# A change to a kernel

A Trainium2 kernel in Tile. Each change is traced through the code before it is run; then its result is given, and at the end why.

## The inputs

From the reference program:

~~~python
kernel_name = 'mk_xattn_ffn_d2_seqx_r4_2a03cb'
~~~

The reference program's inputs, by name, type and shape:

~~~text
x: float32 [4, 512, 512]
ctx_2048: float32 [4, 1024, 512]
mask_BxS2_bk0: bool [4, 1024]
L0_xattn_decay: float32 []
L0_xattn_W_in: float32 [512, 512]
L0_xattn_b_in: float32 [512]
L0_xattn_W_out: float32 [512, 512]
L0_xattn_b_out: float32 [512]
L0_xattn_gamma: float32 [512]
L0_xattn_beta: float32 [512]
L0_ffn_SU_ug: float32 [512]
L0_ffn_SU_dp: float32 [2048]
L0_ffn_Wscale_ug: float32 [4096]
L0_ffn_Wscale_dp: float32 [512]
L0_ffn_W_up: float32 [2048, 512]
L0_ffn_W_gate: float32 [2048, 512]
L0_ffn_W_down: float32 [512, 2048]
L1_ffn_gate_kernel: float32 [512, 32]
L1_ffn_gate_proj: float32 [32, 512, 192]
L1_ffn_up_proj: float32 [32, 512, 192]
L1_ffn_down_proj: float32 [32, 192, 512]
~~~

## The kernel

This version passes the check below. Parts that the changes do not touch are left out, as marked.

~~~python
import math
from contextlib import ExitStack
import concourse.bass as bass
import concourse.tile as tile
from concourse import mybir
from concourse.masks import make_identity, make_upper_triangular
from concourse._compat import with_exitstack
F32 = mybir.dt.float32
I32 = mybir.dt.int32
U8 = mybir.dt.uint8
AF = mybir.ActivationFunctionType
ALU = mybir.AluOpType
AX = mybir.AxisListType
PSUM = bass.MemoryType.PSUM
DRAM = bass.MemoryType.DRAM
P = 128
EPS = 1e-5
NEG = 1e30
TOP_K = 8
EARLY = 6
ER = 2
CUT = 11
FIXED = (
# ... lines 24 to 28 left out
SPARE = 1024
LW = 16
def most_extra(tokens: int, experts: int) -> int:
    pairs, least = tokens * TOP_K, min(t * q for t, q in FIXED)
    return max(
        min(m * -(-(tokens - least) // P), (pairs - m * least + m * (P - 1)) // P)
        for m in range(1, experts + 1)
    )
@with_exitstack
def kernel_body(
# ... lines 39 to 57 left out
    w_down_t: bass.AP,
    router: bass.AP,
    w_gu: bass.AP,
    w_dn: bass.AP,
    hadamard: bass.AP,
    out: bass.AP,
):
    nc = tc.nc
    B, S, D = x.shape
    M = cn.shape[1]
    FF = w_up_t.shape[1]
    E, MI, _ = w_dn.shape
    NT = B * S
    NTT = NT // P
    TPB = S // P
    DC = D // P
    MC = M // P
    FC = FF // P
    NX = most_extra(NT, E)
    LS = NT + 272
    BL = P * SPARE // LW
    IL = -(-(E * LS + P) // BL) * BL
    XW = D + E
    xf = x.rearrange("b s d -> (b s) d")
    of = out.rearrange("b s d -> (b s) d")
    const = ctx.enter_context(tc.tile_pool(name="const", bufs=1))
    small = ctx.enter_context(tc.tile_pool(name="small", bufs=8))
    big = ctx.enter_context(tc.tile_pool(name="big", bufs=1))
    layers = ctx.enter_context(ExitStack())
    lay = layers.enter_context(tc.tile_pool(name="lay", bufs=1))
    dram = ctx.enter_context(tc.tile_pool(name="dram", bufs=1, space=DRAM))
    xn_d = dram.tile([NT + SPARE, XW], F32, name="xn_d")
    xa_d = dram.tile([CUT * P + P, XW], F32, name="xa_d")
    il_d = dram.tile([IL, LW], I32, name="il_d")
    xe_d = dram.tile([1, NX], I32, name="xe_d")
    xi_d = dram.tile([P, NX], I32, name="xi_d")
    hot_d = dram.tile([NX, E], F32, name="hot_d")
    ident = const.tile([P, P], F32, name="ident")
    make_identity(nc, ident)
    ones = const.tile([P, P], F32, name="ones")
    nc.vector.memset(ones, 1.0)
    eps_t = const.tile([P, 1], F32, name="eps_t")
    nc.vector.memset(eps_t, EPS)
    x_sb = lay.tile([P, NTT, D], F32, name="x_sb")
    def blank_rows():
        room = x_sb[:, NTT - TPB :, :].rearrange("p t d -> p (t d)")
        zeros = room[:, :XW]
        nc.gpsimd.memset(zeros, 0.0)
        fill = room[:, SPARE : 2 * SPARE].bitcast(I32)
        some = SPARE // P
        nc.gpsimd.iota(
            fill.rearrange("p (n f w) -> p n f w", f=some, w=LW),
            pattern=[[0, SPARE // LW // some], [1, some], [0, LW]],
            base=NT,
            channel_multiplier=some,
        )
        for i in range(SPARE // P):
# ... lines 115 to 121 left out
    def load_x(b):
        return nc.sync.dma_start(
            out=x_sb[:, b * TPB : (b + 1) * TPB, :],
            in_=xf[b * S : (b + 1) * S, :].rearrange("(c p) d -> p c d", p=P),
        )
    def ln_stats(src):
        st = small.tile([P, 6], F32, tag="st", name="st")
        nc.vector.bn_stats(st, src)
        mv = small.tile([P, 2], F32, tag="mv", name="mv")
        nc.vector.bn_aggr(mv, st)
        sd = small.tile([P, 1], F32, tag="sd", name="sd")
        nc.scalar.activation(sd, mv[:, 1:2], AF.Sqrt, bias=eps_t)
        rstd = small.tile([P, 1], F32, tag="rstd", name="rstd")
        nc.vector.reciprocal(rstd, sd)
        nmr = small.tile([P, 1], F32, tag="nmr", name="nmr")
# ... lines 137 to 140 left out
    def normalize(dst, src):
        _, rstd, nmr = ln_stats(src)
        nc.scalar.activation(dst, src, AF.Identity, bias=nmr, scale=rstd)
    def transpose_to(ps_pool, src, dst):
        n = src.shape[1] // P
        ps = ps_pool.tile([P, 512], F32, tag="tr", name="tr")
        for c in range(n):
            nc.tensor.transpose(
                ps[:, c * P : (c + 1) * P], src[:, c * P : (c + 1) * P], ident
            )
        nc.scalar.copy(dst, ps[:, : n * P].rearrange("p (c t) -> p c t", t=P))
    with tc.tile_pool(name="ffw", bufs=1) as ffw, tc.tile_pool(
        name="fwork", bufs=2
    ) as fwork, tc.tile_pool(name="fh", bufs=4) as fh, tc.tile_pool(
        name="ps_dn", bufs=1, space=PSUM
    ) as ps_dn:
        zero = ctx.enter_context(ExitStack())
        f0 = zero.enter_context(tc.tile_pool(name="f0", bufs=1))
        ps_gu = zero.enter_context(tc.tile_pool(name="ps_gu", bufs=3, space=PSUM))
        ps_t0 = zero.enter_context(tc.tile_pool(name="ps_t0", bufs=1, space=PSUM))
        HS, HB = S // 2, TPB // 2
        def wide(i, n, w):
            return big.tile([P, n, w], F32, tag=f"big{i}", name=f"big{i}")
# ... lines 164 to 168 left out
        kp = ffw.tile([1, 1], F32, name="kp")
        nc.scalar.dma_start(out=kp, in_=decay)
        load_x(0)
        def load_cn(dst, b, c0, n):
            nc.sync.dma_start(
                out=dst,
                in_=cn[b, c0 * P : (c0 + n) * P, :].rearrange("(c p) d -> p c d", p=P),
            )
        def load_square(dst, w):
            nc.sync.dma_start(out=dst, in_=w.rearrange("(c p) e -> p c e", p=P))
# ... lines 179 to 184 left out
        b_in_t = f0.tile([B - 1, D], F32, name="b_in_t")
        nc.sync.dma_start(out=b_in_t, in_=b_in.partition_broadcast(B - 1))
        b_out_t = f0.tile([P, D], F32, name="b_out_t")
        nc.sync.dma_start(out=b_out_t, in_=b_out.partition_broadcast(P))
        gamma_t = ffw.tile([P, D], F32, name="gamma_t")
        nc.sync.dma_start(out=gamma_t, in_=gamma.partition_broadcast(P))
        su_t = ffw.tile([P, D], F32, name="su_t")
        nc.sync.dma_start(out=su_t, in_=su_ug.partition_broadcast(P))
        sud_t = ffw.tile([P, FC], F32, name="sud_t")
        nc.sync.dma_start(out=sud_t, in_=su_dp)
        wsu_t = ffw.tile([P, 2 * FC], F32, name="wsu_t")
        nc.sync.dma_start(out=wsu_t, in_=ws_ug)
        wgu = ffw.tile([P, 2, DC, FF], F32, name="wgu")
        wgt, wup = wgu[:, 0, :, :], wgu[:, 1, :, :]
        wdn = ffw.tile([P, FC, D], F32, name="wdn")
# ... lines 200 to 211 left out
        wsd_t = ffw.tile([P, D], F32, name="wsd_t")
        nc.sync.dma_start(out=wsd_t, in_=ws_dp.partition_broadcast(P))
        def rstd_of(sd):
            rstd = small.tile([P, 1], F32, tag="rstd", name="rstd")
            nc.vector.reciprocal(rstd, sd)
            return rstd
        def stats(src):
            st = small.tile([P, 6], F32, tag="st", name="st")
            nc.vector.bn_stats(st, src)
            mv = small.tile([P, 2], F32, tag="mv", name="mv")
            nc.vector.bn_aggr(mv, st)
            sd = small.tile([P, 1], F32, tag="sd", name="sd")
            nc.scalar.activation(sd, mv[:, 1:2], AF.Sqrt, bias=eps_t)
            return mv, sd
        def scaled(dst, src, mv, sd):
            rstd = rstd_of(sd)
            nmr = small.tile([P, 1], F32, tag="nmr", name="nmr")
            nc.vector.scalar_tensor_tensor(
                out=nmr, in0=mv[:, 0:1], scalar=-1.0, in1=rstd, op0=ALU.mult, op1=ALU.mult
            )
            nc.scalar.activation(dst, src, AF.Identity, bias=nmr, scale=rstd)
        xts, xhs, summ = {}, {}, {}
        def normal_rows(b, ts, ys, got=None):
            if got is None:
                got = {i: stats(x_sb[:, b * TPB + i, :]) for i in ts}
            for i in ts:
                xt = x_sb[:, b * TPB + i, :]
                scaled(ys[i], xt, *got[i])
                nc.gpsimd.tensor_add(xt, xt, beta_t)
        def rows_of(b, ts, ys, mul=None, ps_t=None):
            xs = {i: x_sb[:, b * TPB + i, :] for i in ts}
# ... lines 243 to 259 left out
            for i in ts:
                yield "DVE", 0.4, True, 1.0
                zs[i] = fwork.tile([P, D], F32, tag="z", name="z")
                scaled(zs[i], xs[i], *got[i])
            for i in ts:
                yield "DVE", 2.4, True, 0.3
                (mul or nc.gpsimd.tensor_mul)(zs[i], zs[i], su_t)
                s = fwork.tile([P, D], F32, tag="s", name="s", bufs=1)
                r = fwork.tile([P, D], F32, tag="r", name="r", bufs=1)
# ... lines 269 to 273 left out
        def half_transform(z, s, r):
            zv = z.rearrange("p (h l c) -> p h l c", h=2, l=2)
            sv = s.rearrange("p (h l c) -> p h l c", h=2, l=2)
            nc.vector.tensor_add(sv[:, :, 0, :], zv[:, :, 0, :], zv[:, :, 1, :])
            nc.vector.tensor_sub(sv[:, :, 1, :], zv[:, :, 0, :], zv[:, :, 1, :])
            H = D // 2
            nc.vector.tensor_add(r[:, :H], s[:, :H], s[:, H:])
            nc.vector.tensor_sub(r[:, H:], s[:, :H], s[:, H:])
        def prep_had(b, cols, ps_h=None):
            if b not in xhs:
                xhs[b] = wide(b % 2, DC, S)
            for c in range(DC):
                ps = (ps_h or ps_gu).tile([P, 512], F32, tag="gu", name="gu")
                n = cols.stop - cols.start
                nc.tensor.matmul(ps[:, :n], had, xts[b][:, c, cols], start=True, stop=True)
                nc.scalar.copy(xhs[b][:, c, cols], ps[:, :n])
        def gate_up(b, fc, cols, h, between=lambda: None):
            n = cols.stop - cols.start
            fs = bass.ts(fc, P)
            g = ps_gu.tile([P, 512], F32, tag="gu", name="gu")
            u = ps_gu.tile([P, 512], F32, tag="gu", name="gu")
# ... lines 295 to 302 left out
            sg = f0.tile([P, S], F32, tag="sg", name="sg", bufs=2)
# ... lines 304 to 310 left out
        def accumulators():
            return [
                ps_dn.tile([P, 512], F32, tag=f"dn{i}", name=f"dn{i}") for i in range(TPB)
            ]
        def down(acc, h, fc):
            for i, ps in enumerate(acc):
                nc.tensor.matmul(
                    ps[:, :D], h[:, i * P : (i + 1) * P], wdn[:, fc, :],
                    start=(fc == 0), stop=(fc == FC - 1),
                )
        def finish_rows(b, acc):
            for i, ps in enumerate(acc):
                xt = x_sb[:, b * TPB + i, :]
                y = fwork.tile([P, D], F32, tag="y", name="y")
                nc.vector.tensor_mul(y, ps[:, :D], wsd_t)
                nc.gpsimd.tensor_add(xt, xt, y)
        def prep_summary(b, ps_t=None):
            ps = (ps_t or ps_t0).tile([P, 512], F32, tag="tr", name="tr")
            nc.tensor.matmul(ps[:, :D], pick[:, b - 1, :], summary, start=True, stop=True)
            summ[b] = fwork.tile([P, D], F32, tag="summ", name="summ", bufs=1)
            nc.vector.tensor_copy(summ[b], ps[:, :D])
        class spread:
            def tile(*_, tag, name, n=iter(range(TPB))):
                return ps_dn.tile([P, 512], F32, tag=f"dn{next(n)}", name="tr")
        def to_columns(ps, row, n, rhs):
            w = rhs.shape[-1]
            for c in range(DC):
                nc.tensor.matmul(
                    ps[:, c * w : (c + 1) * w], row[:n, c * P : (c + 1) * P], rhs,
                    start=True, stop=True,
                )
        def product(ps, cols, wt):
            for c in range(DC):
                nc.tensor.matmul(
                    ps, cols[:, c, :], wt[:, c, :], start=(c == 0), stop=(c == DC - 1)
                )
        def with_b_in(dst, ps, n):
            nc.vector.scalar_tensor_tensor(
                out=dst, in0=b_in_t[:n, :], scalar=wbar[:n, :], in1=ps,
                op0=ALU.mult, op1=ALU.add,
            )
        HF = FC // 2
        tws = {}
        def block(b, k, t):
            return xhs[b][:, 2 * k : 2 * k + 2, t * HS : (t + 1) * HS]
        def block_sums(b):
            if b in tws:
                return
            tw = wide((b + 1) % 2, 4, S).rearrange("p i (k s) -> p i k s", s=HS)
            ts = [tw[:, i] for i in range(4)]
            nc.vector.tensor_sub(ts[0], block(b, 0, 1), block(b, 0, 0))
            nc.vector.tensor_sub(ts[2], block(b, 1, 1), block(b, 0, 1))
            nc.vector.tensor_sub(ts[1], block(b, 1, 1), ts[0])
            nc.vector.tensor_sub(ts[3], block(b, 1, 0), ts[1])
            tws[b] = ts
        sums = [None] * 4
        def weight(j, r, k):
            fs = bass.ts(r * HF + j, P)
            return wgu[:, :, 2 * k : 2 * k + 2, fs]
        def weight_sum(i, j):
            new = ffw.tile([P, 2, 2, P], F32, tag=f"s{i}", name=f"s{i}")
            op, a, c = (
                (nc.vector.tensor_add, weight(j, 1, 0), weight(j, 1, 1)),
                (nc.vector.tensor_sub, sums[0], weight(j, 0, 0)),
                (nc.vector.tensor_sub, weight(j, 0, 0), weight(j, 1, 0)),
                (nc.vector.tensor_sub, weight(j, 0, 1), sums[1]),
            )[i]
            op(new, a, c)
            sums[i] = new
        engines = {mybir.EngineType.PE, mybir.EngineType.DVE, mybir.EngineType.Activation}
        with tc.manual_schedule(engines=engines):
            nc.scalar.activation(kp, kp, AF.Sigmoid)
            beta_t = ffw.tile([P, D], F32, name="beta_t")
            nc.scalar.dma_start(out=beta_t, in_=beta.partition_broadcast(P))
            had = ffw.tile([P, P], F32, name="had")
# ... lines 386 to 389 left out
            while n < M:
# ... lines 391 to 396 left out
                if n < M:
                    k2 = small.tile([1, 1], F32, tag="k2", name="k2")
                    nc.vector.tensor_mul(k2, kp, kp)
                    kp = k2
            wps = ps_t0.tile([P, 512], F32, tag="tr", name="tr")
# ... lines 402 to 407 left out
            wcol = ffw.tile([P, MC], F32, name="wcol")
            nc.vector.tensor_copy(wcol, wps[:, :MC])
            wsum = small.tile([P, 1], F32, tag="wsum", name="wsum")
            nc.vector.reduce_sum(wsum, wcol, AX.X)
            got.update({i: stats(x_sb[:, i, :]) for i in range(2, TPB)})
            cps = ps_t0.tile([P, 512], F32, tag="tr", name="tr")
# ... lines 414 to 419 left out
            wbps = ps_gu.tile([P, 512], F32, tag="gu", name="gu")
            nc.tensor.matmul(wbps[:, 0:1], ones, wsum, start=True, stop=True)
            wbar = ffw.tile([P, 1], F32, name="wbar")
            nc.vector.tensor_copy(wbar, wbps[:, 0:1])
            row = fwork.tile([1, D], F32, tag="s", name="s", bufs=1)
            nc.vector.tensor_copy(row, cps[0:1, :D])
            cols = ps_t0.tile([P, 512], F32, tag="tr", name="tr")
            to_columns(cols, row, 1, ones[0:1, 0:1])
            csum = small.tile([P, DC, 1], F32, tag="csum", name="csum", bufs=1)
            nc.vector.tensor_copy(csum, cols[:, :DC].unsqueeze(2))
            sps = ps_gu.tile([P, 512], F32, tag="gu", name="gu")
            product(sps[0:1, :D], csum, win0)
            row = fwork.tile([1, D], F32, tag="r", name="r", bufs=1)
            with_b_in(row, sps[0:1, :D], 1)
            cols = ps_t0.tile([P, 512], F32, tag="tr", name="tr")
            to_columns(cols, row, 1, ones[0:1, :])
            stb = fwork.tile([P, DC, P], F32, tag="z", name="z")
            nc.vector.tensor_copy(stb, cols[:, : DC * P].rearrange("p (c m) -> p c m", m=P))
            sps = ps_gu.tile([P, 512], F32, tag="gu", name="gu")
            product(sps[:, :D], stb, room)
            summ[0] = fwork.tile([P, D], F32, tag="summ", name="summ", bufs=1)
            nc.vector.tensor_add(summ[0], sps[:, :D], b_out_t)
            def fold(cs):
                for c in cs:
                    ps = ps_gu.tile([P, 512], F32, tag="gu", name="gu")
                    nc.tensor.matmul(ps[:, :D], had, wdn[:, c, :], start=True, stop=True)
                    nc.scalar.copy(wdn[:, c, :], ps[:, :D])
# ... lines 447 to 457 left out
            pick = ffw.tile([B - 1, B - 1, P], F32, name="pick")
            one_of = f0.tile([P, B - 1, B - 1], F32, name="one_of")
# ... lines 460 to 465 left out
            def across():
                W = D // 4
# ... lines 468 to 479 left out
            summary = ffw.tile([B - 1, D], F32, name="summary")
            def other_summaries():
# ... lines 482 to 484 left out
                cps = ps_t0.tile([P, 512], F32, tag="tr", name="tr")
                for b in range(1, B):
                    acc = fwork.tile([P, D], F32, tag="y", name="y")
                    for c0 in range(0, MC, 2):
                        part = room[:, c0 % 4 : c0 % 4 + 2, :]
                        load_cn(part, b, c0, 2)
                        for c in range(2):
                            w = wcol[:, c0 + c : c0 + c + 1]
                            yield "DVE", 0.8, False, 0.3
                            if c0 + c == 0:
                                nc.vector.tensor_scalar_mul(acc, part[:, c, :], w)
                            else:
                                nc.vector.scalar_tensor_tensor(
                                    out=acc, in0=part[:, c, :], scalar=w, in1=acc,
# ... lines 499 to 505 left out
                row = fwork.tile([n, D], F32, tag="s", name="s", bufs=1)
                yield "DVE", 0.7, True, 0.3
                nc.vector.tensor_copy(row, cps[:n, :D])
                for wt in (load, room):
                    yield "PE", 1.0, True, 0.3
                    cols = ps_t0.tile([P, 512], F32, tag="tr", name="tr")
                    to_columns(cols, row, n, ident[:n, :n])
                    yield "DVE", 0.2, True, 0.3
                    csum = small.tile([P, DC, n], F32, tag="csum3", name="csum3", bufs=2)
# ... lines 515 to 518 left out
                    ps = ps_t0.tile([P, 512], F32, tag="tr", name="tr")
                    product(ps[:n, :D], csum, wt)
                    yield "DVE", 0.8, True, 0.3
                    if wt is load:
                        row = fwork.tile([n, D], F32, tag="r", name="r", bufs=1)
                        with_b_in(row, ps[:n, :D], n)
                    else:
                        nc.vector.tensor_add(summary, ps[:n, :D], b_out_t[:n, :])
                load_x(1)
                yield "PE", 0.9, True, 6.0
                prep_summary(1)
                y1 = [fwork.tile([P, D], F32, tag="y", name="y") for _ in range(2)] * 2
# ... lines 531 to 536 left out
            def other_half():
                yield from rows_of(0, range(HB, TPB), ys, nc.vector.tensor_mul)
                yield "PE", 1.8, True, 0.6
                prep_had(0, slice(HS, S))
                gen = other_summaries()
                works.append([gen, next(gen), 0.0])
            works = [[g, next(g), 0.0] for g in (other_half(), across())]
            pe = dve = 0.0
            UNIT = 4 * HS * 1.675e-3
            def run(units, to_evict):
# ... lines 547 to 550 left out
                while going:
                    going = False
                    for work in works:
                        gen, (engine, busy, needs, after), ready = work
                        if engine == "PE":
# ... lines 556 to 558 left out
                            work[2] = pe + after
                        else:
                            begins = max(dve, ready if needs else 0.0)
                            if begins > dve + 0.1 or begins + busy > pe + to_evict * UNIT + 1.2:
                                continue
# ... lines 564 to 569 left out
            def evicted():
                nonlocal dve
                dve = max(dve, pe + UNIT) + 0.5
# ... lines 573 to 577 left out
            def down_both(fc, after):
                down(acc[:HB], hid[:, fc, :], fc)
                run(1, 1 + after)
                down(acc[HB:], hs.pop(fc), fc)
                run(1, after)
            LATE = 4
            for fc in range(FC):
                if fc % 2 == 0:
                    h = fh.tile([P, S], F32, tag="h", name="h")
# ... lines 587 to 604 left out
        with tc.tile_pool(name="st", bufs=1) as st, tc.tile_pool(
            name="ps_q", bufs=1, space=PSUM
        ) as ps_q, tc.manual_schedule(engines=engines):
            class in_turn:
                n = 0
                def tile(*_, tag=None, name="q"):
                    i = in_turn.n % 4
                    in_turn.n += 1
                    return ps_q.tile([P, 512], F32, tag=f"q{i}", name=name)
            def products(b, j, among):
                ts = tws[b]
                def product(w, x):
                    q = in_turn.tile()
                    for m in range(2):
                        for k in range(2):
                            nc.tensor.matmul(
                                q[:, m * HS : (m + 1) * HS], w[:, m, k, :], x[:, k, :],
                                start=(k == 0), stop=(k == 1),
                            )
                    return q
                h = [fh.tile([P, S], F32, tag="h", name="h") for _ in range(2)]
                p1, u1, u2 = (
                    st.tile([P, 512], F32, tag=f"u{i}", name=f"u{i}") for i in range(3)
                )
                def gate(q, r):
                    fc = r * HF + j
                    sg = st.tile([P, HS], F32, tag="sg", name="sg", bufs=2)
                    nc.scalar.activation(
                        sg, q[:, :HS], AF.Silu, scale=wsu_t[:, FC + fc : FC + fc + 1]
                    )
                    return sg
                def up(q, r, t, sg):
                    fc = r * HF + j
                    nc.vector.scalar_tensor_tensor(
                        out=h[r][:, t * HS : (t + 1) * HS], in0=q[:, HS:],
                        scalar=wsu_t[:, fc : fc + 1], in1=sg, op0=ALU.mult, op1=ALU.mult,
                    )
# ... lines 642 to 671 left out
            def side(b):
                groups = [range(HB), range(HB, TPB)]
                got, gens = {}, {}
                def look(g):
                    got[g] = {i: stats(x_sb[:, b * TPB + i, :]) for i in groups[g]}
                def begin(g):
                    ys = [fwork.tile([P, D], F32, tag="y", name="y") for _ in range(2)] * 2
                    normal_rows(b, groups[g], ys, got[g])
                    gens[g] = rows_of(b, groups[g], ys, None, in_turn)
                    next(gens[g])
                def step(g, n=1):
                    for _ in range(n):
                        next(gens[g], None)
                def ready():
                    prep_had(b, slice(0, S), in_turn)
                    block_sums(b)
# ... lines 688 to 705 left out
            def down_of(work, among=lambda: None):
                b, j, h = work
                if j == 0:
                    accs[b] = accumulators()
                down(accs[b], h[0], j)
                among()
                down(accs[b], h[1], HF + j)
                if j == HF - 1:
                    finish_rows(b, accs.pop(b))
            for b in range(1, B):
# ... lines 716 to 722 left out
                for j in range(HF):
                    def at(place):
                        todo.get((j, place), lambda: None)()
                    h = products(b, j, lambda: at(0))
                    at(1)
                    if j == 0:
                        if work:
                            down_of(work)
                        at(2)
                    else:
                        down_of(work, lambda: at(2))
                    work = (b, j, h)
            down_of(work)
    route_p = ctx.enter_context(tc.tile_pool(name="route", bufs=1, side="right"))
    K = TOP_K
    upper = route_p.tile([P, P], F32, name="upper")
    make_upper_triangular(nc, upper, 1.0, diag=False)
    ie_i = route_p.tile([P, E], I32, name="ie_i")
    nc.gpsimd.iota(ie_i, pattern=[[1, E]], base=0, channel_multiplier=0)
    ie = route_p.tile([P, E], F32, name="ie")
    nc.vector.tensor_copy(ie, ie_i)
    first = route_p.tile([P, E], F32, name="first")
    nc.vector.tensor_scalar(
        out=first, in0=ie, scalar1=LS / P, scalar2=1.0 / P, op0=ALU.mult, op1=ALU.add
    )
    tok = route_p.tile([P, NTT], I32, name="tok")
    nc.gpsimd.iota(tok, pattern=[[P, NTT]], base=0, channel_multiplier=1)
    base1 = route_p.tile([P, E], F32, name="base1")
    nc.vector.tensor_scalar(
        out=base1, in0=ie, scalar1=float(LS), scalar2=1.0, op0=ALU.mult, op1=ALU.add
    )
    nc.vector.tensor_scalar_add(base1[:, :EARLY], base1[:, :EARLY], float(ER * P))
    early1 = route_p.tile([P, E], F32, name="early1")
    nc.vector.memset(early1, 0.0)
    nc.vector.tensor_copy(early1[:, :EARLY], base1[:, :EARLY])
    most = route_p.tile([P, E], F32, name="most")
    for r, (nt, q) in enumerate(FIXED):
        nc.gpsimd.memset(most[:, r : r + 1], float(nt * q))
    xr_all = route_p.tile([P, 4, XW], F32, name="xr")
    xrs = [xr_all[:, i, :] for i in range(4)]
    slots = route_p.tile([P, NTT * K], I32, name="slots")
    cnt = route_p.tile([P, E], F32, name="cnt")
    big3 = ctx.enter_context(tc.tile_pool(name="big3", bufs=1, side="right"))
    ew = ctx.enter_context(tc.tile_pool(name="ew", bufs=3, side="right"))
    def fetch(e):
        gu = ew.tile([P, DC, 2 * MI], F32, tag="gu", name="gu")
        d1 = ew.tile([P, D], F32, tag="d1", name="d1")
        d2 = ew.tile([P, D], F32, tag="d2", name="d2")
        one = bass.ds(e, 1)
        nc.sync.dma_start(out=gu, in_=w_gu[one].rearrange("e p c m -> p (e c) m"))
        nc.sync.dma_start(out=d1, in_=w_dn[one, 0:P, :].rearrange("e p d -> (e p) d"))
        nc.sync.dma_start(out=d2[M2:, :], in_=w_dn[one, P:, :].rearrange("e p d -> (e p) d"))
        return gu, d1, d2
    gathers = []
    def gather(xg, src, idx, rows):
        ins = nc.gpsimd.indirect_dma_start(
            out=xg,
            out_offset=None,
            in_=src[:, :],
            in_offset=bass.IndirectOffsetOnAxis(ap=idx, axis=0),
            bounds_check=rows - 1,
            oob_is_err=False,
        ).ins
        gathers.append(ins)
        return ins
    def read_lists(dst, src):
        ins = nc.sync.dma_start(out=dst, in_=src).ins
        for s in scatters:
            tc.add_manual_dep(
                ins, s.name,
                mybir.DependencyInfo(mybir.DependencyClass.Sync, mybir.DependencyReason.DATA),
                reason="lists written",
            )
    scatters, begun = [], []
    ps_t = ctx.enter_context(
        tc.tile_pool(name="ps_t", bufs=2, space=PSUM, reuse_waits="tile")
    )
    ps_o = ctx.enter_context(
        tc.tile_pool(name="ps_o", bufs=2, space=PSUM, reuse_waits="tile")
    )
    M2 = MI - P
    UP, LOW = slice(M2, P), slice(0, M2)
    early_p = ctx.enter_context(ExitStack())
    ee = early_p.enter_context(tc.tile_pool(name="ee", bufs=2, side="right"))
    with tc.tile_pool(name="ctx2", bufs=1) as ctx2, tc.tile_pool(
        name="aw", bufs=2
    ) as aw:
        aps_s = ctx.enter_context(ExitStack())
        ps_s = aps_s.enter_context(tc.tile_pool(name="ps_s", bufs=2, space=PSUM))
        router_t = aw.tile([P, DC, E], F32, tag="router", name="router_t", bufs=1)
        nc.sync.dma_start(out=router_t, in_=router.rearrange("(c p) e -> p c e", p=P))
        scale = 1.0 / math.sqrt(D)
        keys, values, biases, valids = {}, {}, {}, {}
        def load_ctx(b):
            def half_of(i, n, w):
                pool = ctx2 if b % 2 else big3 if i == 3 else big
                i = (2, 0, 1, 3)[i]
                return pool.tile([P, n, w], F32, tag=f"big{i}", name=f"big{i}")
            keys[b] = [half_of(i, DC, M // 2) for i in range(2)]
            values[b] = [half_of(2 + i, MC // 2, D) for i in range(2)]
            for h in range(2):
                half = bass.ts(h, M // 2)
                nc.sync.dma_start(
                    out=keys[b][h], in_=ct[b, :, half].rearrange("(c p) m -> p c m", p=P)
                )
            for h in range(2):
                half = bass.ts(h, M // 2)
                nc.sync.dma_start(
                    out=values[b][h], in_=cn[b, half, :].rearrange("(c p) d -> p c d", p=P)
                )
            mrow = aw.tile([P, M], U8, tag="mrow", name="mrow")
            nc.scalar.dma_start(out=mrow, in_=mask[b].partition_broadcast(P))
            biases[b] = aw.tile([P, M], F32, tag="mb", name="mb")
            nc.vector.tensor_scalar(
                out=biases[b], in0=mrow, scalar1=NEG, scalar2=-NEG, op0=ALU.mult, op1=ALU.add
            )
            valids[b] = aw.tile([P, 1], F32, tag="valid", name="valid")
            nc.vector.reduce_max(valids[b], mrow, AX.X)
        xns, probs, chosen = {}, {}, {}
        early, early_xg = [], {}
        run = first
        def norm_q(t):
            xns[t] = aw.tile([P, D], F32, tag="xq", name="xq")
            normalize(xns[t], x_sb[:, t, :])
        def scores(t):
            b = t // TPB
            qt = aw.tile([P, DC, P], F32, tag="qt", name="qt")
            transpose_to(ps_t, xns.pop(t), qt)
            ps = ps_s.tile([P, M], F32, tag="sc", name="sc")
            for h in range(2):
                for c in range(DC):
                    nc.tensor.matmul(
                        ps[:, bass.ts(h, M // 2)], qt[:, c, :], keys[b][h][:, c, :],
                        start=(c == 0), stop=(c == DC - 1),
                    )
            s = aw.tile([P, M], F32, tag="s", name="s", bufs=3)
            nc.vector.scalar_tensor_tensor(
                out=s, in0=ps, scalar=scale, in1=biases[b], op0=ALU.mult, op1=ALU.add
            )
            nmx = small.tile([P, 1], F32, tag="nmx", name="nmx")
            nc.vector.tensor_reduce(nmx, s, AX.X, ALU.max, negate=True)
            den = small.tile([P, 1], F32, tag="den", name="den")
            nc.scalar.activation(s, s, AF.Exp, bias=nmx, accum_out=den)
            rinv = small.tile([P, 1], F32, tag="rinv", name="rinv")
            nc.vector.reciprocal(rinv, den)
            nc.vector.tensor_mul(rinv, rinv, valids[b])
            probs[t] = (s, rinv)
        def readout(t, among=lambda: None):
            b = t // TPB
            s, rinv = probs.pop(t)
            pt = aw.tile([P, MC, P], F32, tag="pt", name="pt")
# ... lines 874 to 878 left out
            ps = ps_o.tile([P, 512], F32, tag="o", name="o")
# ... lines 880 to 893 left out
        def choose(t):
            xr = xrs[t % len(xrs)]
            rt = aw.tile([P, DC, P], F32, tag="rt", name="rt")
            transpose_to(ps_t, xr[:, :D], rt)
            yield
            ps = ps_o.tile([P, 512], F32, tag="o", name="o")
            for c in range(DC):
                nc.tensor.matmul(
                    ps[:, :E], rt[:, c, :], router_t[:, c, :], start=(c == 0), stop=(c == DC - 1)
                )
            lg = aw.tile([P, E], F32, tag="lg", name="lg")
            nc.vector.tensor_copy(lg, ps[:, :E])
            top = small.tile([P, K], F32, tag="top", name="top")
            nc.vector.max(top, lg)
            nmx = small.tile([P, 1], F32, tag="nmt", name="nmt")
            nc.vector.tensor_scalar_mul(nmx, top[:, 0:1], -1.0)
            ex = aw.tile([P, E], F32, tag="ex", name="ex")
            nc.scalar.activation(ex, lg, AF.Exp, bias=nmx)
            sel = aw.tile([P, E], F32, tag="sel", name="sel", bufs=3)
            nc.vector.match_replace(sel, top, lg, -3.0e38)
            nc.vector.tensor_single_scalar(sel, sel, -2.9e38, ALU.is_lt)
            den = small.tile([P, 1], F32, tag="dent", name="dent")
# ... lines 916 to 924 left out
        def place_rows(t):
            nonlocal run
            sel = chosen.pop(t)
            ps = ps_o.tile([P, 512], F32, tag="o", name="o")
            nc.tensor.matmul(ps[:, :E], upper, sel, start=True, stop=False)
            nc.tensor.matmul(ps[:, :E], ones, run, start=False, stop=True)
            nxt = aw.tile([P, E], F32, tag="run", name="run")
            nc.vector.tensor_add(nxt, run, sel)
            run = nxt
            val = aw.tile([P, E], F32, tag="val", name="val")
            nc.vector.tensor_mul(val, ps[:, :E], sel)
            slot1 = small.tile([P, K], F32, tag="slot1", name="slot1")
            nc.vector.max(slot1, val)
            nc.vector.tensor_scalar_add(slots[:, t * K : (t + 1) * K], slot1, -1.0)
            entry = aw.tile([P, LW], I32, tag="entry", name="entry")
            nc.vector.tensor_copy(entry, tok[:, t : t + 1].to_broadcast([P, LW]))
            for k in range(K):
                j = t * K + k
                ins = nc.gpsimd.indirect_dma_start(
                    out=il_d[:, :],
                    out_offset=bass.IndirectOffsetOnAxis(ap=slots[:, j : j + 1], axis=0),
                    in_=entry,
                    in_offset=None,
                    bounds_check=IL - 1,
                    oob_is_err=False,
                ).ins
                if scatters:
                    tc.declare_no_dep(ins, group="rows", reason="rows of different pairs")
                tc.add_to_no_dep_group("rows", ins)
                scatters.append(ins)
        def start_early():
            nonlocal run
            ps = ps_o.tile([P, 512], F32, tag="o", name="o")
            nc.tensor.matmul(ps[:, :E], ones, run, start=True, stop=True)
            nxt = aw.tile([P, E], F32, tag="run", name="run")
            nc.vector.tensor_tensor(nxt, ps[:, :E], early1, ALU.max)
            run = aw.tile([P, E], F32, tag="run", name="run")
            nc.vector.tensor_scalar_mul(run, nxt, 1.0 / P)
            entries = ee.tile([P, ER * P], F32, tag="h1", name="h1").bitcast(I32)
            entries = entries[:, : EARLY * ER * LW].rearrange("p (e v) -> p e v", e=EARLY)
            read_lists(
                entries,
# ... lines 967 to 970 left out
            ids = route_p.tile([P, EARLY, ER], I32, name="ids")
            nc.vector.tensor_copy(
                ids, entries.rearrange("p e (c w) -> p e c w", w=LW)[:, :, :, 0]
            )
            near = route_p.tile([P, EARLY, ER], I32, name="near")
            nc.vector.tensor_scalar_min(near, ids, float(CUT * P))
            early.extend((ids[:, e, :], near[:, e, :]) for e in range(EARLY))
        def early_rows(e):
            if e < 4:
                i = (2, 0, 1, 3)[e]
                pool = big3 if i == 3 else big
                xg = pool.tile([P, ER, XW], F32, tag=f"big{i}", name=f"big{i}")
            else:
                xg = ee.tile([P, ER, XW], F32, tag="xg", name="xg")
            for c in range(ER):
                gather(xg[:, c, :], xa_d, early[e][1][:, c : c + 1], CUT * P + P)
            early_xg[e] = xg
        load_ctx(0)
        def whole(gen):
            for _ in gen:
                pass
        for step in range(NTT):
            if step % TPB == 1 and step // TPB + 1 < B:
                load_ctx(step // TPB + 1)
            norm_q(step)
            if 1 <= step:
                scores(step - 1)
            if 2 <= step:
                whole(readout(step - 2))
            if 3 <= step:
                whole(choose(step - 3))
            if 4 <= step:
                place_rows(step - 4)
            if step - 4 == CUT - 1:
# ... lines 1005 to 1013 left out
        def dn_tile():
            dn_at.append(None)
            pool, tag = banks[len(dn_at) % len(banks)]
            return pool.tile([P, 512], F32, tag=tag, name="dn")
        def copy(i, dst, ps):
            if i % 2:
                nc.vector.tensor_copy(dst, ps)
            else:
                nc.scalar.copy(dst, ps)
        def silu_up(mul_in, h1, h2, sg, s2, nt, q):
            n = nt * q
            nc.scalar.activation(sg[:, :n], mul_in()[:, :n], AF.Silu)
            mul = nc.vector.tensor_mul(h1[:, :n], mul_in()[:, :n], sg[:, :n]).ins
            p = mul_in()
            nc.scalar.activation(s2[M2:, :n], p[:M2, :n], AF.Silu)
            for o in range(min(2, nt)):
                def odd(v):
                    return v.rearrange("p (t q) -> p t q", q=q)[:, o::2, :]
                half = LOW if o else UP
                nc.vector.tensor_mul(odd(h2[half, :n]), odd(p[M2:, :n]), odd(s2[M2:, :n]))
            return mul
        def down(h1, h2, nt, q, d1, d2):
            ps = [dn_tile() for _ in range(nt)]
            for i, p in enumerate(ps):
                nc.tensor.matmul(p[:q, :D], h1[:, bass.ts(i, q)], d1, start=True, stop=False)
            for i, p in enumerate(ps):
                half = LOW if i % 2 else UP
                nc.tensor.matmul(
                    p[:q, :D], h2[half, bass.ts(i, q)], d2[half, :], start=False, stop=True
                )
            return ps
        def finish(i, ps, y, weight):
            if i % 2:
                nc.vector.tensor_scalar_mul(y, ps, weight)
            else:
                nc.scalar.activation(y, ps, AF.Copy, scale=weight)
        xgts, hs = {}, {}
        def T(e):
            xgt = xgts[e] = ee.tile([P, DC, ER * P], F32, tag="xgt", name="xgt")
            for c in range(DC):
                ps = ps_t.tile([P, 512], F32, tag="tr", name="tr")
                for h in range(ER):
                    nc.tensor.transpose(
                        ps[:, h * P : (h + 1) * P],
                        early_xg[e][:, h, c * P : (c + 1) * P], ident,
                    )
                copy(c, xgt[:, c, :], ps[:, : ER * P])
                yield
        def G(e, fill=iter(()), between=lambda: None):
            xgt = xgts.pop(e)
            h1, h2 = (ee.tile([P, ER * P], F32, tag=f"h{i}", name=f"h{i}") for i in (1, 2))
            sg, s2 = (
                ee.tile([P, ER * P], F32, tag=f"sg{i}", name=f"sg{i}", bufs=1) for i in (1, 2)
            )
            order = iter(range(3))
            def product():
# ... lines 1070 to 1072 left out
                p = ps_g.tile([P, 512], F32, tag="g", name="g")
# ... lines 1074 to 1084 left out
        def D_(e):
            xg = early_xg[e]
            _, d1, d2 = wts.pop(e)
            for i, p in enumerate(down(*hs.pop(e), ER, P, d1, d2)):
                finish(i, p[:, :D], xg[:, i, :D], xg[:, i, D + e : D + e + 1])
            if e + 3 < EARLY:
                wts[e + 3] = fetch(e + 3)
        last = NTT - 1
        scores(last)
        aps_s.close()
        ps_g = ctx.enter_context(
            tc.tile_pool(name="ps_g", bufs=2, space=PSUM, reuse_waits="tile")
        )
        ps_d = ctx.enter_context(
            tc.tile_pool(name="ps_d", bufs=2, space=PSUM, reuse_waits="tile")
# ... lines 1100 to 1102 left out
        with tc.manual_schedule(engines=order):
            t0, t1 = T(0), T(1)
            def parts_of(*steps):
                steps = iter(steps)
                return lambda: next(steps, lambda: None)()
            def lists_and_rows(t, e):
                place_rows(t)
                with tc.issue_after(scatters[-1]):
                    early_rows(e)
# ... lines 1112 to 1129 left out
            ps = ps_o.tile([P, 512], F32, tag="o", name="o")
# ... lines 1131 to 1133 left out
    TM = max(t for t, _ in FIXED)
    banks = [(ps_d, "d")] * 2 + [(ps_o, "o")] * 2
    with tc.tile_pool(name="rw", bufs=1, reuse_waits="tile") as rw, tc.tile_pool(
        name="er", bufs=3, reuse_waits="tile"
    ) as er, tc.tile_pool(name="ei", bufs=2, reuse_waits="tile") as ei:
        square = [P, E, E]
        def outer(v):
            return v.unsqueeze(2).to_broadcast(square)
        def inner(v):
            return v.unsqueeze(1).to_broadcast(square)
        room = xr_all[:, :3, :].rearrange("p t d -> p (t d)")
        sq = room[:, : E * E].rearrange("p (a b) -> p a b", b=E)
# ... lines 1146 to 1153 left out
        hot = rw.tile(square, F32, name="hot")
        nc.vector.tensor_tensor(hot, inner(rank), outer(ie), ALU.is_equal)
        def by_rank(name, v, dtype=F32, scale=1.0, shift=0.0):
            nc.vector.tensor_mul(sq, hot, inner(v))
            f = next(rooms)
            nc.vector.reduce_sum(f, sq, AX.X)
            if dtype == F32:
                return f
            i = rw.tile([P, E], dtype, name=name)
            nc.vector.tensor_scalar_add(i, f, shift)
            return i
        order_i = by_rank("order", ie, I32)
        start_i = by_rank("start", base1, I32, shift=-1.0)
        def number(tile_, r, top):
            reg = nc.sync.alloc_register(f"r{tile_.name}{r}")
            tc.keep_in_program_order(
                nc.sync.load(reg, tile_[0:1, r : r + 1], bass_reorder=False)
            )
            return nc.sync.snap(reg, donate=True, min_val=0, max_val=top)
        def turn(xg, t0, nt, q):
            xgt = ei.tile([P, DC, 512], F32, tag="xgt", name="xgt")
            for c in range(DC):
                ps = ps_t.tile([P, 512], F32, tag="tr", name="tr")
                for h in range(nt):
                    nc.tensor.transpose(
                        ps[:, h * q : (h + 1) * q],
                        xg[:q, t0 + h, c * P : (c + 1) * P],
                        ident[:q, :q],
                    )
                copy(c, xgt[:, c, : nt * q], ps[:, : nt * q])
            return xgt
        def gate_up(gu, xgt, nt, q):
            n = nt * q
            h1, h2 = (ei.tile([P, 512], F32, tag=t, name=t) for t in ("h1", "h2"))
            sg, s2 = (ei.tile([P, 512], F32, tag=t, name=t, bufs=1) for t in ("sg", "s2"))
            order = iter(range(3))
            def product():
                k = next(order)
                p = ps_g.tile([P, 512], F32, tag="g", name="g")
                for c in range(DC):
                    nc.tensor.matmul(
                        p[:, :n], gu[:, c, k * P : (k + 1) * P], xgt[:, c, :n],
                        start=(c == 0), stop=(c == DC - 1),
                    )
                return p
# ... lines 1199 to 1201 left out
        def add_rows(y, idx):
            ins = nc.gpsimd.indirect_dma_start(
                out=of[:, :],
                out_offset=bass.IndirectOffsetOnAxis(ap=idx, axis=0),
# ... lines 1206 to 1215 left out
            for s in adds[-2]:
                tc.add_manual_dep(
# ... lines 1218 to 1224 left out
        def weights_of(xg, one, nt, q):
            w8 = er.tile([P, TM, E], F32, tag="w8", name="w8", bufs=1)
            w = er.tile([P, TM], F32, tag="w", name="w")
            nc.vector.tensor_mul(
                w8[:q, :nt, :], xg[:q, :nt, D:], one[:q].unsqueeze(1).to_broadcast([q, nt, E])
            )
            nc.vector.reduce_sum(w[:q, :nt], w8[:q, :nt, :], AX.X)
            return w
        class Fixed:
            def __init__(self, r, nt, q):
                self.r, self.nt, self.q = r, nt, q
            def load_list(self):
                nt, q = self.nt, self.q
                at = number(start_i, self.r, (E - 1) * LS)
                ids = er.tile([P, TM, LW], I32, tag="ids", name="ids", bufs=8)
                read_lists(
                    ids[:q, :nt, :].rearrange("p c w -> p (c w)"),
                    il_d[bass.ds(at, nt * q), :].rearrange("(p c) w -> p (c w)", c=nt),
                )
                self.ids = ids
            def load_rows(self):
                nt, q = self.nt, self.q
                self.xg = er.tile([P, TM, XW], F32, tag="xg", name="xg")
                for c in range(nt):
                    gather(self.xg[:q, c, :], xn_d, self.ids[:q, c, 0:1], NT + SPARE)
            def load_weights(self):
                self.wt = fetch(number(order_i, self.r, E - 1))
            def weights(self):
                return weights_of(self.xg, hot[:, self.r, :], self.nt, self.q)
        def output(x, t0, nt, h1, h2, w):
            q = x.q
            ps = down(h1, h2, nt, q, x.wt[1], x.wt[2])
            y = er.tile([P, 4, D], F32, tag="y", name="y")
            for i in range(nt):
                finish(i, ps[i][:q, :D], y[:q, i, :], w[:q, t0 + i : t0 + i + 1])
            with tc.issue_after(gathers[-1]):
                for i in range(nt):
                    add_rows(y[:q, i, :], x.ids[:q, t0 + i, 0:1])
# ... lines 1263 to 1277 left out
        def early_adds(e, after):
            with tc.issue_after(after):
                for i in range(ER):
                    add_rows(early_xg[e][:, i, :D], early[e][0][:, i : i + 1])
            adds.append([])
        LISTS = 5
# ... lines 1284 to 1309 left out
        def turned(k, t0, nt):
            xgt = turn(work[k].xg, t0, nt, work[k].q)
            if t0 + nt == work[k].nt and k + 3 < len(work):
                work[k + 3].load_rows()
            return xgt
# ... lines 1315 to 1336 left out
        n_f = rw.tile([P, E], F32, name="n_f")
        nc.vector.tensor_sub(n_f, by_rank("rows", cnt), most)
        n_i = rw.tile([P, E], I32, name="n_i")
# ... lines 1340 to 1344 left out
        nx_f = rw.tile([P, 1], F32, name="nx_f")
        nc.vector.reduce_sum(nx_f, n_f, AX.X)
        nx_i = rw.tile([1, 1], I32, name="nx_i")
        nc.vector.tensor_copy(nx_i, nx_f[0:1])
        nx = nc.values_load(nx_i[0:1, 0:1], min_val=0, max_val=NX)
        with tc.If(nx > 0):
            xe_i, xi = rw.tile([1, NX], I32, name="xe_i"), rw.tile([P, NX], I32, name="xi")
            with tc.tile_pool(name="rx", bufs=1) as rx:
                ends, step = n_f, 1
                while step < E:
                    nxt = rx.tile([P, E], F32, name=f"ends{step}")
# ... lines 1356 to 1358 left out
                ix_i = rx.tile([P, NX], I32, name="ix_i")
                nc.gpsimd.iota(ix_i, pattern=[[1, NX]], base=0, channel_multiplier=0)
                ix = rx.tile([P, NX], F32, name="ix")
                nc.vector.tensor_copy(ix, ix_i)
                pi = rx.tile([P, 1], I32, name="pi")
                nc.gpsimd.iota(pi, pattern=[[0, 1]], base=0, channel_multiplier=1)
                pf = rx.tile([P, 1], F32, name="pf")
                nc.vector.tensor_copy(pf, pi)
                order_f = rx.tile([P, E], F32, name="order_f")
                nc.vector.tensor_copy(order_f, order_i)
                first_r = rx.tile([P, E], F32, name="first_r")
                nc.vector.tensor_copy(first_r, start_i)
                nc.vector.tensor_add(first_r, first_r, most)
                ex = rx.tile([P, NX], F32, name="ex")
                at = rx.tile([P, NX], F32, name="at")
                row = rx.tile([P, NX], F32, name="row")
                for n0 in range(0, NX, 64):
                    ns = slice(n0, min(n0 + 64, NX))
                    shape = [P, ns.stop - n0, E]
                    def by_tile(v):
                        return v[:, ns].unsqueeze(2).to_broadcast(shape)
                    def by_expert(v):
                        return v.unsqueeze(1).to_broadcast(shape)
                    tab = big.tile(shape, F32, tag="big0", name="big0")
                    one = big.tile(shape, F32, tag="big1", name="big1")
# ... lines 1384 to 1404 left out
            with tc.For_i(0, nx, 1) as i:
                one = bass.ds(i, 1)
                e_t = er.tile([1, 1], I32, tag="e_t", name="e_t", bufs=1)
                nc.sync.dma_start(out=e_t, in_=xe_d[:, one])
                row = er.tile([P, 1], I32, tag="row", name="row", bufs=1)
                nc.sync.dma_start(out=row, in_=xi_d[:, one])
                hot_t = er.tile([P, E], F32, tag="hot", name="hot", bufs=1)
# ... lines 1412 to 1414 left out
                entry = er.tile([P, LW], I32, tag="ids1", name="ids1", bufs=1)
                gather(entry, il_d, row, IL)
                ids = entry.unsqueeze(1)
                e = nc.sync.value_load(e_t[0:1, 0:1], min_val=0, max_val=E - 1)
                x = Fixed(0, 1, P)
                x.wt, x.ids = fetch(e), ids
                x.xg = er.tile([P, TM, XW], F32, tag="xg", name="xg")
                gather(x.xg[:, 0, :], xn_d, entry[:, 0:1], NT + SPARE)
                hs = gate_up(x.wt[0], turn(x.xg, 0, 1, P), 1, P)
                output(x, 0, 1, *hs[:2], weights_of(x.xg, hot_t, 1, P))
                adds.append([])
_OUTS = [((4, 512, 512), "float32")]
def _laid_out(inputs):
    import numpy as np
    a = {k: np.asarray(v) for k, v in inputs.items()}
    def cols(v):
        return v.reshape(-1, P).T
# ... lines 1432 to 1438 left out
    laid = {
# ... lines 1440 to 1456 left out
        "w_down_t": a["L0_ffn_W_down"].T,
        "router": a["L1_ffn_gate_kernel"],
        "w_gu": gu,
        "w_dn": a["L1_ffn_down_proj"],
# ... lines 1461 to 1463 left out
def kernel(**inputs):
# ... lines 1465 to 1469 left out
    for name, a in _laid_out(inputs).items():
        arrays[f"in_{name}_dram"] = a
        args.append(
            nc.dram_tensor(
# ... lines 1474 to 1476 left out
    for i, (shape, dtype) in enumerate(_OUTS):
        dt = mybir.dt.from_np(_np.dtype(dtype))
        args.append(nc.dram_tensor(f"out_{i}_dram", shape, dt, kind="ExternalOutput").ap())
# ... lines 1480 to 1485 left out
~~~

## The check

Each version is built for the chip and then run in the instruction-level simulator with its race detector on. The run must end, and the outputs must be finite and agree with the reference within bounds. A version can fail by a data race, a semaphore race, a deadlock, NaN or inf, wrong values, a read of memory that it has not written, or a refusal by the build. The simulator fills memory that was never written with NaN and refuses most reads of bytes that still belong to an earlier tile. Tile gives a tile its slot at its first write; tiles of one tag take their slots in the order in which the code first writes them, while other ready work may be reordered; a deadlock over slots is found when the kernel is built.

## Change 1, to the kernel above

~~~diff
--- before.py
+++ after.py
@@ -745,8 +745,6 @@
     nc.vector.tensor_scalar(
         out=first, in0=ie, scalar1=LS / P, scalar2=1.0 / P, op0=ALU.mult, op1=ALU.add
     )
-    tok = route_p.tile([P, NTT], I32, name="tok")
-    nc.gpsimd.iota(tok, pattern=[[P, NTT]], base=0, channel_multiplier=1)
     base1 = route_p.tile([P, E], F32, name="base1")
     nc.vector.tensor_scalar(
         out=base1, in0=ie, scalar1=float(LS), scalar2=1.0, op0=ALU.mult, op1=ALU.add
@@ -810,7 +808,7 @@
         aps_s = ctx.enter_context(ExitStack())
         ps_s = aps_s.enter_context(tc.tile_pool(name="ps_s", bufs=2, space=PSUM))
         router_t = aw.tile([P, DC, E], F32, tag="router", name="router_t", bufs=1)
-        nc.sync.dma_start(out=router_t, in_=router.rearrange("(c p) e -> p c e", p=P))
+        first_q = big.tile([P, 4, D], F32, tag="big0", name="big0")
         scale = 1.0 / math.sqrt(D)
         keys, values, biases, valids = {}, {}, {}, {}
         def load_ctx(b):
@@ -842,7 +840,7 @@
         early, early_xg = [], {}
         run = first
         def norm_q(t):
-            xns[t] = aw.tile([P, D], F32, tag="xq", name="xq")
+            xns[t] = first_q[:, t, :] if t < 1 else aw.tile([P, D], F32, tag="xq", name="xq")
             normalize(xns[t], x_sb[:, t, :])
         def scores(t):
             b = t // TPB
@@ -937,7 +935,7 @@
             nc.vector.max(slot1, val)
             nc.vector.tensor_scalar_add(slots[:, t * K : (t + 1) * K], slot1, -1.0)
             entry = aw.tile([P, LW], I32, tag="entry", name="entry")
-            nc.vector.tensor_copy(entry, tok[:, t : t + 1].to_broadcast([P, LW]))
+            nc.gpsimd.iota(entry, pattern=[[0, LW]], base=t * P, channel_multiplier=1)
             for k in range(K):
                 j = t * K + k
                 ins = nc.gpsimd.indirect_dma_start(
@@ -986,6 +984,7 @@
                 gather(xg[:, c, :], xa_d, early[e][1][:, c : c + 1], CUT * P + P)
             early_xg[e] = xg
         load_ctx(0)
+        nc.sync.dma_start(out=router_t, in_=router.rearrange("(c p) e -> p c e", p=P))
         def whole(gen):
             for _ in gen:
                 pass
~~~

### Trace

1. The hunks, in the diff's order.
   - `tok`, a [128, NTT] I32 tile in `route_p`, and its iota are removed.
   - The `router_t` DMA is taken out of its old place, and `first_q`, a [P, 4, D] F32 tile of pool `big`, tag "big0", is declared there.
   - `norm_q` makes `xns[0]` the view `first_q[:, 0, :]`. Other steps keep tag "xq" of `aw`.
   - `entry` in `place_rows` is written by a GpSimd iota instead of a VectorE copy from `tok`.
   - The `router_t` DMA is reissued after `load_ctx(0)`.

2. Removal of `tok`: does another reader remain? The only printed reader was `nc.vector.tensor_copy(entry, tok[:, t : t + 1].to_broadcast([P, LW]))`, which is replaced. Its values were p + 128·t, from `pattern=[[P, NTT]]` with `channel_multiplier=1`. The new iota has `pattern=[[0, LW]]`, `base=t * P` and multiplier 1. At t=0 partition 5 gives 5 in all 16 words; at t=7 it gives 901; at t=15 it gives 1925. These are the same values.

3. Is the new iota legal, and ordered with its consumer? `entry` is an SBUF I32 tile of `aw`, and GpSimd may write SBUF; iota is work for that engine. The scatters that follow name `in_=entry`, so Tile records the dependency on the iota. The no-dep group "rows" is declared among the scatters, so the iota is outside it. The tag "entry" takes the pool's 2 buffers: at t=2 the iota takes the slot of t=0 and waits for its eight scatters, as the copy did. This closes.

4. Router move: the first reader is `router_t[:, c, :]` in `choose`, first called at step 3 as `choose(0)`. The DMA is now issued after `load_ctx(0)` and before the step loop, so the write precedes the read in the code and the dependency is tracked. `router_t` is the sole tile of its tag. This closes.

5. Shape and space of `first_q`. The output is (4, 512, 512), so D=512, and 4·512·4 = 8192 bytes per partition. Tag "big0" already holds `wide(0, DC, S)`, which is 4·512·4 = 8192 bytes, so the slot does not grow. The view `first_q[:, 0, :]` is [128, 512], and `transpose_to` takes n = 512/128 = 4 from it. This is legal.

6. Who else holds "big0"? `load_ctx(0)` uses `pool = ctx2 if b % 2 else big3 if i == 3 else big` and `i = (2, 0, 1, 3)[i]`. For b=0: `keys[0][0]` is big2, `keys[0][1]` is big0 of `big`, `values[0][0]` is big1, and `values[0][1]` is big3 of pool `big3`. The pool is `big` with `bufs=1`, so `first_q` and `keys[0][1]` share one slot.

7. Which of the two takes the slot first? The `tile()` call of `first_q` stands earlier, but the slot goes to the first write. In code order, `load_ctx(0)` writes `keys[0][1]` by `nc.sync.dma_start(out=keys[b][h], ...)`. Then step 0 runs `norm_q(0)`, whose `normalize(xns[t], x_sb[:, t, :])` is the first write of `first_q`. So `keys[0][1]` takes the slot, and `first_q` must wait for its release.

8. When is `keys[0][1]` released? After its last reader. TPB = 512/128 = 4, so `scores(0)` to `scores(3)` read `keys[b][h][:, c, :]` with b=0 and h=1.
   - `scores(0)` begins with `transpose_to(ps_t, xns.pop(t), qt)`, which reads `first_q[:, 0, :]`. Its matmuls need `qt` before they read `keys[0][1]`.
   - So the write of `first_q` waits for the `scores(0)` matmuls, those wait for `qt`, and `qt` waits for the write of `first_q`.

9. Could reordering break the ring? The first writes of one tag stay in code order, so `first_q` cannot overtake `keys[0][1]`. Both are live at once in a single buffer, and no other slot of "big0" exists in `big`. The cycle closes with no dependence on data or timing.

10. Later tenants of big0, in `load_ctx(2)` and `early_rows(1)`, come after these and are never reached. The left-out parts of `choose` and `start_early` do not bear on this cycle.

11. Weighing: the router move and the iota are sound. The aliasing of `first_q` with `keys[0][1]` is certain on every schedule, and it is met when slots are assigned during the build, before any value is computed. The forecast is a deadlock over the single "big0" slot.

Verdict before the run: it deadlocks (chance of passing: 3 in 100).

### Result

The version deadlocked.

~~~text
DeadlockException: Deadlock detected!
Tile big2_4175 (needed by I-4179, InstDMACopy from kernel.py::823) is waiting for a slot of tag 'big2' (without tag= or offset=, a tile's tag is its name) of pool 'big' (bufs=1); all of that tag's slots are held by big2_3788.
Tile big0_3787 (needed by I-3813, InstActivation from kernel.py::143) is waiting for a slot of tag 'big0' (without tag= or offset=, a tile's tag is its name) of pool 'big' (bufs=1); all of that tag's slots are held by big0_3789.
Tile big1_4177 (needed by I-4181, InstDMACopy from kernel.py::828) is waiting for a slot of tag 'big1' (without tag= or offset=, a tile's tag is its name) of pool 'big' (bufs=1); all of that tag's slots are held by big1_3790.
Tile entry_4437 (needed by I-4438, InstIota from kernel.py::938) is waiting for a slot of tag 'entry' (without tag= or offset=, a tile's tag is its name) of pool 'aw' (bufs=2); all of that tag's slots are held by entry_4149, entry_4300.
Tile mb_4185 (needed by I-4186, InstTensorScalarPtr from kernel.py::834) is waiting for a slot of tag 'mb' (without tag= or offset=, a tile's tag is its name) of pool 'aw' (bufs=2); all of that tag's slots are held by mb_3798, mb_3824.
Tile valid_4187 (needed by I-4188, InstTensorReduce from kernel.py::838) is waiting for a slot of tag 'valid' (without tag= or offset=, a tile's tag is its name) of pool 'aw' (bufs=2); all of that tag's slots are held by valid_3800, valid_3826.
Tile big3_4178 (needed by I-4182, InstDMACopy from kernel.py::828) is waiting for a slot of tag 'big3' (without tag= or offset=, a tile's tag is its name) of pool 'big3' (bufs=1); all of that tag's slots are held by big3_3791.
Tile big2_4737 (needed by I-4741, InstDMACopy from kernel.py::823) is waiting for a slot of tag 'big2' (without tag= or offset=, a tile's tag is its name) of pool 'ctx2' (bufs=1); all of that tag's slots are held by big2_3814.
[cut]
~~~

## Trying a fix

Steps 6 to 9 found this fault. The message's big0_3787 is `first_q`, held off at line 143 by big0_3789, `keys[0][1]`; the rest of the printed list, which is cut, shows the queue behind it. The repair must let `norm_q(0)` write before `load_ctx(0)` does.

~~~diff
--- before.py
+++ after.py
@@ -984,4 +984,5 @@
                 gather(xg[:, c, :], xa_d, early[e][1][:, c : c + 1], CUT * P + P)
             early_xg[e] = xg
+        norm_q(0)
         load_ctx(0)
         nc.sync.dma_start(out=router_t, in_=router.rearrange("(c p) e -> p c e", p=P))
@@ -992,5 +993,6 @@
             if step % TPB == 1 and step // TPB + 1 < B:
                 load_ctx(step // TPB + 1)
-            norm_q(step)
+            if step:
+                norm_q(step)
             if 1 <= step:
                 scores(step - 1)
~~~

`first_q` now takes "big0" first, and `keys[0][1]` waits only for the transposes of `scores(0)`, which need no key, so the ring is open. The DMA waits for readers that stand later in the code, as `values[2][0]` already waits for `readout(3)`. The space total is unchanged. A second fault hidden in the iota or the left-out closing schedule remains possible but unlikely. Chance of passing: 90 in 100.

The patched version passed the check.

The run confirms that the ring is gone and the outputs agree; the patched version was not run on a chip. The patch cures the fault and keeps `first_q`, the iota and the router move. Its price is one more wait: the `keys[0][1]` DMA now waits for the transposes of `scores(0)`. "The repair must let `norm_q(0)` write before `load_ctx(0)` does" is too strong: a slot apart from `keys[0][1]`, such as tag "xq", also removes the ring.

## Why change 1 failed

A tile gets its slot at its first write, and first writes of one tag keep code order; this is Tile's rule. A wait for a reader that stands later in the code is harmless unless that reader needs the waiting tile, directly or through other instructions, or is held behind the waiting write by a fixed order of instructions; here the matmuls of `scores(0)` need `first_q` through `qt`. Before the change `xns[0]` lay in tag "xq" of `aw`, so no query shared a slot with the keys it meets.

The build stops while instructions are being ordered, so no program exists and nothing reaches a chip.

The trace in hindsight. The forecast was right. Steps 6 to 8 decided it, and they hold: the tag mapping, the first write in code order, and the read of `first_q` ahead of the matmuls on which the release of `keys[0][1]` depends. Recounted: 5, 901 and 1925 for partition 5; 8192 bytes each for `first_q` and `wide(0, DC, S)`; `choose(0)` at step 3; eight scatters per `entry`.

The patched version keeps the router move, the iota and the shared slot, and passes. That agrees with steps 2 to 5 and shows that the order of the two first writes, not the sharing of the slot by itself, closed the ring. Step 10 leaves out one printed later tenant of "big0", the tile `tab` under `tc.If(nx > 0)`; it does not bear on the ring. The verdict on the deadlock used no left-out line.

To carry over. When a change puts a new tile on an existing tag, order the tag's tiles by their first writes in the code, not by their `tile()` calls. Where all slots are held, as soon happens with `bufs=1`, check whether any use that a holder's release waits for depends, directly or through other instructions, on the tile that waits.
